# Retuning when the guest work in the spare PSUM accumulator is queued, ranked and held, and when the residual tile counts as loaded

A Trainium2 kernel in Tile, reviewed for correctness before it was run.

## The reference

~~~python
import numpy as np
import jax
import jax.numpy as jnp
def _softmax(x, axis=-1):
    return jax.nn.softmax(x, axis=axis)
def _gelu(x):
    return jax.nn.gelu(x, approximate=True)
def _silu(x):
    return jax.nn.silu(x)
def _sigmoid(x):
    return jax.nn.sigmoid(x)
def _layernorm(x, axis=-1, eps=1e-5):
    m = jnp.mean(x, axis=axis, keepdims=True)
    v = jnp.var(x, axis=axis, keepdims=True)
    return (x - m) / jnp.sqrt(v + eps)
def _scatter_add(tgt, idx, src, axis=0):
    return tgt.at[idx].add(src)
def _segment_sum(src, seg, n):
    return jax.ops.segment_sum(src, seg, n)
kernel_name = 'mk_conv_preact_d2_conv_nchw192_b24503'
def setup_inputs(seed: int = 0):
    np.random.seed(seed)
    _w = jnp.asarray
    def _rec_inputs():
        import jax
        import jax.numpy as jnp
        _gk = jax.random.key(seed)
        x = -0.0001538 + 1 * jax.random.normal(jax.random.fold_in(_gk, 1), (8, 192, 64, 64), jnp.float32)
        return x
    x = _rec_inputs()
    def _L0_conv_setup():
        import jax, jax.numpy as jnp
        import numpy as np
        B, C, H, W = (8, 192, 64, 64)
        RED = 8
        CR = C // RED
        def prelu(x, a):
            return jnp.where(x >= 0, x, a * x)
        def conv1x1(x, w, b):
            return jnp.einsum('bchw,oc->bohw', x, w) + b[None, :, None, None]
        key = jax.random.key(seed)
        ks = jax.random.split(key, 7)
        scale1 = 1.0 / np.sqrt(C)
        return {'x': jax.random.normal(ks[0], (B, C, H, W), dtype=jnp.float32), 'w1': jax.random.uniform(ks[1], (CR, C), jnp.float32, -scale1, scale1), 'b1': jnp.zeros((CR,), jnp.float32), 'a1': jnp.full((1,), 0.25, jnp.float32), 'w2': jax.random.uniform(ks[2], (CR, C), jnp.float32, -scale1, scale1), 'b2': jnp.zeros((CR,), jnp.float32), 'a2': jnp.full((1,), 0.25, jnp.float32), 'wa': jax.random.uniform(ks[3], (C, C), jnp.float32, -scale1, scale1), 'ba': jnp.zeros((C,), jnp.float32), 'aa': jnp.full((1,), 0.25, jnp.float32)}
    _L0_conv_all = _L0_conv_setup()
    _L0_conv_in = {k: v for k, v in _L0_conv_all.items() if k in ('w1', 'b1', 'a1', 'w2', 'b2', 'a2', 'wa', 'ba', 'aa', )}
    del _L0_conv_all
    def _L1_conv_setup():
        import jax, jax.numpy as jnp
        import numpy as np
        CHANNEL = 192
        FILTERS = (1, 3, 3, 3, 1)
        N_LAYERS = 4
        INIT_SCALE = 10.0
        def _logits_cumulative(logits, ms, bs, fs):
            for i in range(N_LAYERS):
                logits = jnp.einsum('cij,cjn->cin', jax.nn.softplus(ms[i]), logits) + bs[i]
                if i < N_LAYERS - 1:
                    logits = logits + jnp.tanh(fs[i]) * jnp.tanh(logits)
            return logits
        key = jax.random.key(seed)
        keys = jax.random.split(key, 16)
        x = jax.random.normal(keys[0], (16, CHANNEL, 64, 64), dtype=jnp.float32)
        scale = INIT_SCALE ** (1.0 / N_LAYERS)
        inp = {'x': x}
        for i in range(N_LAYERS):
            f_in, f_out = (FILTERS[i], FILTERS[i + 1])
            init = float(np.log(np.expm1(1.0 / scale / f_out)))
            inp[f'm{i}'] = jnp.full((CHANNEL, f_out, f_in), init, dtype=jnp.float32)
            inp[f'b{i}'] = jax.random.uniform(keys[1 + i], (CHANNEL, f_out, 1), minval=-0.5, maxval=0.5, dtype=jnp.float32)
            if i < N_LAYERS - 1:
                inp[f'f{i}'] = jnp.zeros((CHANNEL, f_out, 1), dtype=jnp.float32)
        return inp
    _L1_conv_all = _L1_conv_setup()
    _L1_conv_in = {k: v for k, v in _L1_conv_all.items() if k in ('m0', 'm1', 'm2', 'm3', 'b0', 'b1', 'b2', 'b3', 'f0', 'f1', 'f2', )}
    del _L1_conv_all
    return {
        "x": x,
        "L0_conv_w1": _L0_conv_in["w1"],
        "L0_conv_b1": _L0_conv_in["b1"],
        "L0_conv_a1": _L0_conv_in["a1"],
        "L0_conv_w2": _L0_conv_in["w2"],
        "L0_conv_b2": _L0_conv_in["b2"],
        "L0_conv_a2": _L0_conv_in["a2"],
        "L0_conv_wa": _L0_conv_in["wa"],
        "L0_conv_ba": _L0_conv_in["ba"],
        "L0_conv_aa": _L0_conv_in["aa"],
        "L1_conv_m0": _L1_conv_in["m0"],
        "L1_conv_m1": _L1_conv_in["m1"],
        "L1_conv_m2": _L1_conv_in["m2"],
        "L1_conv_m3": _L1_conv_in["m3"],
        "L1_conv_b0": _L1_conv_in["b0"],
        "L1_conv_b1": _L1_conv_in["b1"],
        "L1_conv_b2": _L1_conv_in["b2"],
        "L1_conv_b3": _L1_conv_in["b3"],
        "L1_conv_f0": _L1_conv_in["f0"],
        "L1_conv_f1": _L1_conv_in["f1"],
        "L1_conv_f2": _L1_conv_in["f2"],
    }
def reference(x, L0_conv_w1, L0_conv_b1, L0_conv_a1, L0_conv_w2, L0_conv_b2, L0_conv_a2, L0_conv_wa, L0_conv_ba, L0_conv_aa, L1_conv_m0, L1_conv_m1, L1_conv_m2, L1_conv_m3, L1_conv_b0, L1_conv_b1, L1_conv_b2, L1_conv_b3, L1_conv_f0, L1_conv_f1, L1_conv_f2):
    import jax
    import jax.numpy as jnp
    def _L0_conv_ref(x, w1, b1, a1, w2, b2, a2, wa, ba, aa):
        import jax, jax.numpy as jnp
        import numpy as np
        B, C, H, W = (8, 192, 64, 64)
        RED = 8
        CR = C // RED
        def prelu(x, a):
            return jnp.where(x >= 0, x, a * x)
        def conv1x1(x, w, b):
            return jnp.einsum('bchw,oc->bohw', x, w) + b[None, :, None, None]
        b, c, h, w = x.shape
        hw = h * w
        q = prelu(conv1x1(x, w1, b1), a1)
        k = prelu(conv1x1(x, w2, b2), a2)
        v = prelu(conv1x1(x, wa, ba), aa)
        q = q.reshape(b, -1, hw).transpose(0, 2, 1)
        k = k.reshape(b, -1, hw)
        score = jax.nn.softmax(jnp.einsum('bnc,bcm->bnm', q, k), axis=2)
        v = v.reshape(b, c, hw).transpose(0, 2, 1)
        out = jnp.einsum('bnm,bmc->bnc', score, v)
        return out.transpose(0, 2, 1).reshape(b, c, h, w)
    def _L1_conv_ref(x, m0, m1, m2, m3, b0, b1, b2, b3, f0, f1, f2):
        import jax, jax.numpy as jnp
        import numpy as np
        CHANNEL = 192
        FILTERS = (1, 3, 3, 3, 1)
        N_LAYERS = 4
        INIT_SCALE = 10.0
        def _logits_cumulative(logits, ms, bs, fs):
            for i in range(N_LAYERS):
                logits = jnp.einsum('cij,cjn->cin', jax.nn.softplus(ms[i]), logits) + bs[i]
                if i < N_LAYERS - 1:
                    logits = logits + jnp.tanh(fs[i]) * jnp.tanh(logits)
            return logits
        ms = (m0, m1, m2, m3)
        bs = (b0, b1, b2, b3)
        fs = (f0, f1, f2)
        B, C, H, W = x.shape
        xr = jnp.transpose(x, (1, 0, 2, 3)).reshape(C, 1, -1)
        lower = _logits_cumulative(xr - 0.5, ms, bs, fs)
        upper = _logits_cumulative(xr + 0.5, ms, bs, fs)
        sign = jax.lax.stop_gradient(-jnp.sign(lower + upper))
        likelihood = jnp.abs(jax.nn.sigmoid(sign * upper) - jax.nn.sigmoid(sign * lower))
        likelihood = jnp.maximum(likelihood, 1e-06)
        likelihood = likelihood.reshape(C, B, H, W)
        return jnp.transpose(likelihood, (1, 0, 2, 3))
    def _gn(v, G=32, eps=1e-5):
        B_, C_, H_, W_ = v.shape
        g = v.reshape(B_, G, C_ // G, H_, W_)
        m = jnp.mean(g, axis=(2, 3, 4), keepdims=True)
        s = jnp.var(g, axis=(2, 3, 4), keepdims=True)
        return ((g - m) / jnp.sqrt(s + eps)).reshape(v.shape)
    def _ln_c(v, eps=1e-6):
        m = jnp.mean(v, axis=1, keepdims=True)
        s = jnp.var(v, axis=1, keepdims=True)
        return (v - m) / jnp.sqrt(s + eps)
    def _ln_t(v, eps=1e-5):
        m = jnp.mean(v, axis=-1, keepdims=True)
        s = jnp.var(v, axis=-1, keepdims=True)
        return (v - m) / jnp.sqrt(s + eps)
    def _to_tokens(v):
        B_, C_, H_, W_ = v.shape
        return v.reshape(B_, C_, H_ * W_).transpose(0, 2, 1)
    def _from_tokens(t, like):
        B_, C_, H_, W_ = like.shape
        return t.transpose(0, 2, 1).reshape(B_, C_, H_, W_)
    x = x + _L0_conv_ref(_gn(x), L0_conv_w1, L0_conv_b1, L0_conv_a1, L0_conv_w2, L0_conv_b2, L0_conv_a2, L0_conv_wa, L0_conv_ba, L0_conv_aa)
    x = x + _L1_conv_ref(_gn(x), L1_conv_m0, L1_conv_m1, L1_conv_m2, L1_conv_m3, L1_conv_b0, L1_conv_b1, L1_conv_b2, L1_conv_b3, L1_conv_f0, L1_conv_f1, L1_conv_f2)
    return x
_drawn_inputs = setup_inputs
def setup_inputs(seed=0):
    import zlib
    import numpy as np
    out = dict(_drawn_inputs(seed))
    spreads = {'L0_conv_b1': (0.0, 2.0),
     'L0_conv_b2': (0.0, 2.0),
     'L0_conv_ba': (0.0, 0.1),
     'L1_conv_m0': (-1.5790714025497437, 0.6),
     'L1_conv_m1': (-1.5790714025497437, 0.6),
     'L1_conv_m2': (-1.5790714025497437, 0.6),
     'L1_conv_m3': (-0.2813340127468109, 0.6),
     'L1_conv_f0': (0.0, 2.0),
     'L1_conv_f1': (0.0, 2.0),
     'L1_conv_f2': (0.0, 2.0)}
    factors = {'L1_conv_b0': 200.0, 'L1_conv_b1': 176.301, 'L1_conv_b2': 200.0, 'L1_conv_b3': 196.094}
    for name, (base, spread) in spreads.items():
        noise = np.random.default_rng([zlib.crc32(name.encode()), seed]).standard_normal(out[name].shape)
        drawn = base * np.exp(spread * noise) if base else spread * noise
        out[name] = jnp.asarray(drawn.astype(out[name].dtype))
    for name, factor in factors.items():
        out[name] = (out[name] * factor).astype(out[name].dtype)
    return out
~~~

## The kernel before

This version deadlocked:

~~~text
DeadlockException: Deadlock detected!
Tile o0_1_5_5951 (needed by I-6000, InstActivation from kernel.py::606) is waiting for a slot of tag 'o0' of pool 'work' (bufs=1); all of that tag's slots are held by o0_1_4_5510.
Tile sc_1_6_4_6033 (needed by I-6035, InstMatmult from kernel.py::572) is waiting for a slot of tag 'sc' of pool 'ps_sc' (bufs=1); all of that tag's slots are held by sc_1_6_3_6009.
If the tiles on a line above must be live at the same time, raise bufs= for their tag or give some of them another tag.
  line 957, in kernel: with _tile.TileContext(nc) as tc:
~~~

~~~python
from collections import deque
from contextlib import ExitStack
import concourse.bass as bass
import concourse.tile as tile
from concourse import mybir
from concourse.masks import make_identity
from concourse._compat import with_exitstack
F32 = mybir.dt.float32
AF = mybir.ActivationFunctionType
ALU = mybir.AluOpType
AX = mybir.AxisListType
PSUM = bass.MemoryType.PSUM
@with_exitstack
def kernel_body(
    ctx: ExitStack,
    tc: tile.TileContext,
    x: bass.AP,
    w1t: bass.AP,
    b1: bass.AP,
    a1: bass.AP,
    w2t: bass.AP,
    b2: bass.AP,
    a2: bass.AP,
    wat: bass.AP,
    ba: bass.AP,
    aa: bass.AP,
    m0: bass.AP,
    m1: bass.AP,
    m2: bass.AP,
    m3: bass.AP,
    c0: bass.AP,
    c1: bass.AP,
    c2: bass.AP,
    c3: bass.AP,
    f0: bass.AP,
    f1: bass.AP,
    f2: bass.AP,
    out: bass.AP,
):
    nc = tc.nc
    B, C, H, W = x.shape
    N = H * W
    CR = w1t.shape[1]
    F = 512
    NB = N // F
    NC = NB // 2
    P = F // 2
    NP = 2 * NC
    R = C // 3
    STEPS = 16
    IMG = NB * STEPS
    LEAD = STEPS + 6
    ORDER = (0, 2, 1, 3)
    last = B * IMG
    xv = x.rearrange("b (r g) y z -> b r g (y z)", g=3)
    ov = out.rearrange("b (r g) y z -> b r g (y z)", g=3)
    const = ctx.enter_context(tc.tile_pool(name="const", bufs=1))
    xpool = ctx.enter_context(tc.tile_pool(name="xpool", bufs=3))
    xin = ctx.enter_context(tc.tile_pool(name="xin", bufs=1))
    vpool = ctx.enter_context(tc.tile_pool(name="vpool", bufs=1))
    fold = ctx.enter_context(tc.tile_pool(name="fold", bufs=1))
    kpool = ctx.enter_context(tc.tile_pool(name="kpool", bufs=2))
    work = ctx.enter_context(tc.tile_pool(name="work", bufs=1))
    small = ctx.enter_context(tc.tile_pool(name="small", bufs=2))
    dens = ctx.enter_context(tc.tile_pool(name="dens", bufs=1))
    ps_sc = ctx.enter_context(tc.tile_pool(name="ps_sc", bufs=1, space=PSUM))
    ps_mx = ctx.enter_context(tc.tile_pool(name="ps_mx", bufs=1, space=PSUM))
    ps_b = ctx.enter_context(tc.tile_pool(name="ps_b", bufs=1, space=PSUM))
    turns = []
    for i in range(2):
        turn = ps_b.tile([128, 2, F], F32, tag=f"b{i}", name=f"b{i}")
        turns.append(turn)
    ctx.enter_context(tc.manual_schedule())
    def load(t, b, c, n):
        for s in range(2):
            at = s * N // 2 + c * n
            nc.sync.dma_start(out=t[R * s : R * s + R], in_=xv[b, :, :, at : at + n])
    bufs = []
    for i in range(17):
        buf = dens.tile([128, 2 * F], F32, tag=f"d{i}", name=f"d{i}")
        bufs.append(buf)
    xi = {}
    spare = []
    for i in range(4):
        t = xin.tile([128, 3, P], F32, tag=f"xi{i}", name=f"xi{i}")
        spare.append(t)
    free = {"xi": 4, "xc": 3}
    def visit(b, d, what):
        free["xi"] -= 1
        t = xi[what, b, d] = spare.pop(0)
        load(t, b, d, P)
    def leave(b, d, what):
        if what == "first":
            return
        free["xi"] += 1
        spare.append(xi.pop((what, b, d)))
    for d in range(NP):
        xi["first", 0, d] = bufs[3 + d][:, 0 : 3 * P].rearrange("p (g n) -> p g n", g=3)
        load(xi["first", 0, d], 0, d, P)
    ident = const.tile([128, 128], F32, name="ident")
    make_identity(nc, ident)
    gavg = const.tile([128, 128], F32, name="gavg")
    gq = gavg.rearrange("p (s a b) -> p s a b", s=2, b=2)
    idq = ident.rearrange("p (s a b) -> p s a b", s=2, b=2)
    gs = bufs[2][:, 0 : R // 2]
    nc.vector.tensor_tensor(gs, idq[:, 0, :, 0], idq[:, 0, :, 1], ALU.add)
    nc.vector.tensor_tensor(gs, gs, idq[:, 1, :, 0], ALU.add)
    nc.vector.tensor_tensor(gs, gs, idq[:, 1, :, 1], ALU.add)
    nc.vector.tensor_scalar(gs, gs, 0.25, None, ALU.mult)
    for s in range(2):
        for i in range(2):
            nc.vector.tensor_copy(gq[:, s, :, i], gs)
    slope = const.tile([128, 3], F32, name="slope")
    for i, a in enumerate((a1, a2, aa)):
        nc.scalar.dma_start(out=slope[:, i : i + 1], in_=a.partition_broadcast(128))
    nslope = const.tile([128, 3], F32, name="nslope")
    nc.vector.tensor_scalar(nslope, slope, -1.0, None, ALU.mult)
    w1r = const.tile([128, 3, 128], F32, name="w1r")
    w2r = const.tile([128, 3, 128], F32, name="w2r")
    wa_sb = const.tile([128, 3, C], F32, name="wa_sb")
    bq = const.tile([128, 2], F32, name="bq")
    bk = const.tile([128, 2], F32, name="bk")
    ba_row = const.tile([128, C], F32, name="ba_row")
    one_row = const.tile([128, 128], F32, name="one_row")
    for t in (w1r, w2r, bq, ba_row, one_row):
        nc.vector.memset(t, 0.0)
    nc.vector.memset(one_row[0:1], 1.0)
    nc.vector.memset(one_row[R : R + 1], 1.0)
    nc.vector.tensor_reduce(out=bk[:, 0:1], in_=ident[:, CR::32], axis=AX.X, op=ALU.add)
    for k in range(4):
        nc.scalar.dma_start(out=bq[32 * k : 32 * k + CR, 0:1], in_=b1.unsqueeze(1))
        nc.scalar.dma_start(out=bk[32 * k : 32 * k + CR, 0:1], in_=b2.unsqueeze(1))
    for t in (bq, bk):
        nc.vector.tensor_scalar(t[:, 1:2], t[:, 0:1], -1.0, None, ALU.mult)
    st = bufs[0]
    s1 = st[:, 0 : 3 * CR].rearrange("p (g o) -> p g o", g=3)
    s2 = st[:, 3 * CR : 6 * CR].rearrange("p (g o) -> p g o", g=3)
    sa = st[:, 6 * CR : 6 * CR + 3 * C].rearrange("p (g o) -> p g o", g=3)
    sb = st[:, 6 * CR + 3 * C : 6 * CR + 4 * C]
    for s in range(2):
        p = slice(R * s, R * s + R)
        nc.scalar.dma_start(out=s1[p], in_=w1t.rearrange("(r g) o -> r g o", g=3))
        nc.scalar.dma_start(out=s2[p], in_=w2t.rearrange("(r g) o -> r g o", g=3))
        nc.scalar.dma_start(out=sa[p], in_=wat.rearrange("(r g) o -> r g o", g=3))
        nc.scalar.dma_start(out=sb[R * s : R * s + 1], in_=ba.unsqueeze(0))
    for k in range(4):
        at = slice(32 * k, 32 * k + CR)
        nc.vector.tensor_copy(w1r[:, :, at], s1)
        p = slice(R * (k % 2), R * (k % 2) + R)
        nc.vector.tensor_copy(w2r[p, :, at], s2[p])
    for g in range(3):
        nc.vector.tensor_copy(
            wa_sb[:, g, :].rearrange("p (h r) -> p h r", h=3),
            sa[:, g, :].rearrange("p (r h) -> p h r", h=3),
        )
    for s in range(2):
        p = slice(R * s, R * s + 1)
        nc.vector.tensor_copy(
            ba_row[p].rearrange("p (h r) -> p h r", h=3),
            sb[p].rearrange("p (r h) -> p h r", h=3),
        )
    negmax = const.tile([128, 4, 128], F32, name="negmax")
    nc.gpsimd.memset(negmax, 0.0)
    mm = const.tile([128, 3, 24], F32, name="mm")
    cb = const.tile([128, 3, 10], F32, name="cb")
    ff = const.tile([128, 3, 9], F32, name="ff")
    for src, dst, at, n in (
        (m0, mm, 0, 3), (m1, mm, 3, 9), (m2, mm, 12, 9), (m3, mm, 21, 3),
        (c0, cb, 0, 3), (c1, cb, 3, 3), (c2, cb, 6, 3), (c3, cb, 9, 1),
        (f0, ff, 0, 3), (f1, ff, 3, 3), (f2, ff, 6, 3),
    ):
        for s in range(2):
            nc.scalar.dma_start(
                out=dst[R * s : R * s + R, :, at : at + n],
                in_=src.rearrange("(r g) i j -> r g (i j)", g=3),
            )
    wsp = const.tile([128, 3, 24], F32, name="wsp")
    tf = const.tile([128, 3, 9], F32, name="tf")
    la = const.tile([128, 3, 3], F32, name="la")
    lb = const.tile([128, 3, 3], F32, name="lb")
    lc = const.tile([128, 3, 9], F32, name="lc")
    sp = bufs[1][:, 0:432].rearrange("p (a g n) -> p a g n", a=6, g=3)
    e = sp[:, 0]
    nc.vector.scalar_tensor_tensor(e, mm, -1.0, mm, ALU.mult, ALU.max)
    nc.scalar.activation(e, e, AF.Exp, scale=-1.0)
    d = sp[:, 1]
    nc.vector.tensor_scalar(d, e, 2.0, None, ALU.add)
    nc.vector.reciprocal(d, d)
    s = sp[:, 2]
    nc.vector.tensor_tensor(s, e, d, ALU.mult)
    z = sp[:, 3]
    nc.vector.tensor_tensor(z, s, s, ALU.mult)
    p = sp[:, 4]
    nc.vector.tensor_scalar(p, z, 1.0 / 15.0, None, ALU.mult)
    for k in (13.0, 11.0, 9.0, 7.0, 5.0, 3.0):
        nc.vector.scalar_tensor_tensor(p, p, 1.0 / k, z, ALU.add, ALU.mult)
    nc.vector.scalar_tensor_tensor(p, p, 1.0, s, ALU.add, ALU.mult)
    nc.vector.tensor_scalar(d, mm, 0.0, None, ALU.max)
    nc.vector.scalar_tensor_tensor(wsp, p, 2.0, d, ALU.mult, ALU.add)
    nc.scalar.activation(tf, ff, AF.Tanh)
    q = sp[:, 5, :, 0:3]
    nc.vector.tensor_copy(lb, cb[:, :, 3:6])
    for j in range(3):
        w1j = wsp[:, :, 3 + j : 12 : 3]
        nc.vector.tensor_tensor(
            lc[:, :, j::3], w1j, tf[:, :, j : j + 1].to_broadcast([128, 3, 3]), ALU.mult
        )
        nc.vector.tensor_tensor(
            q, w1j, cb[:, :, j : j + 1].to_broadcast([128, 3, 3]), ALU.mult
        )
        nc.vector.tensor_tensor(lb, lb, q, ALU.add)
        dst = q if j else la
        nc.vector.tensor_tensor(
            dst, w1j, wsp[:, :, j : j + 1].to_broadcast([128, 3, 3]), ALU.mult
        )
        if j:
            nc.vector.tensor_tensor(la, la, q, ALU.add)
    wx = const.tile([128, 3, 2, 3], F32, name="wx")
    bx = const.tile([128, 2, 3, 2, 3], F32, name="bx")
    nc.vector.tensor_copy(wx[:, :, 0, :], wsp[:, :, 0:3])
    nc.vector.tensor_copy(wx[:, :, 1, :], la)
    for i, k in enumerate((-0.5, 0.5)):
        nc.vector.scalar_tensor_tensor(
            bx[:, i, :, 0, :], wsp[:, :, 0:3], k, cb[:, :, 0:3], ALU.mult, ALU.add
        )
        nc.vector.scalar_tensor_tensor(bx[:, i, :, 1, :], la, k, lb, ALU.mult, ALU.add)
    due = {}
    now = [0]
    def at(t, fn, cost=0.0, act=0.0, pe=0.0):
        due.setdefault(max(t, now[0]), []).append((fn, cost, act, pe))
    credit = {"DVE": 0.0, "ACT": 0.0}
    units = deque()
    jobs = []
    guest = [0, 0]
    stream = [False]
    loads = deque()
    def job(make, hold, rank=3, banks=1, cols=0):
        jobs.append((rank, make, hold, banks, cols))
        jobs.sort(key=lambda j: j[0])
    def misc():
        return turns[(now[0] // STEPS + 1) % 2]
    scratch = []
    for k, cols in (("a", F), ("b", 2 * C)):
        pair = []
        for i in range(2):
            u = work.tile([128, cols], F32, tag=f"pr{k}{i}", name=f"pr{k}{i}")
            pair.append(u)
        scratch.append(pair)
    ready = [0, 0]
    def start_job(t):
        p = t % STEPS
        for n, (rank, make, hold, banks, cols) in enumerate(jobs):
            if stream[0] and (p < 3 or p + hold >= STEPS):
                continue
            at_ = [i for i in range(2) if guest[i] <= t]
            if len(at_) < banks:
                if rank < 2:
                    return
                continue
            k = [i for i in (1, 0) if ready[i] <= t and scratch[i][0].shape[1] >= cols]
            if cols and not k:
                continue
            del jobs[n]
            pm = misc()
            for i in at_[:banks]:
                guest[i] = t + hold + 1
            if cols:
                ready[k[0]] = t + 2
            parts = make(pm if banks == 2 else pm[:, at_[0], :], scratch[k[0]] if cols else None)
            for i, fn, cost, act, pe in parts:
                at(t + i, fn, cost, act, pe)
            return
    def request(kind, fn):
        loads.append((kind, fn))
    def run_due(t):
        todo = due.get(t, [])
        i = 0
        while i < len(todo):
            fn, cost, act, pe = todo[i]
            fn()
            credit["DVE"] += pe - cost
            credit["ACT"] += pe - act
            i += 1
        due.pop(t, None)
    def work_off(t, rate):
        now[0] = t
        run_due(t)
        start_job(t)
        run_due(t)
        held = set()
        for kind, fn in list(loads):
            if kind == "xi":
                room = free["xi"] - max(0, 2 - sum(k[0] == "q" for k in xi))
            else:
                room = free["xc" if kind == "xc" else "xi"]
            if room > 0 and kind not in held:
                loads.remove((kind, fn))
                fn()
            else:
                held.add(kind)
        density_step(t, rate)
    stats = {}
    norms = {}
    def norm_stat(key, k, src):
        if key not in stats:
            stats[key] = small.tile(
                [128, 24, 6], F32, tag="st", bufs=2, name=f"st_{key[0]}_{key[1]}"
            )
        nc.vector.bn_stats(stats[key][:, k, :], src)
    def norm_end(key, n, t, then=None):
        nm = f"{key[0]}_{key[1]}"
        cell = {}
        def first():
            mv = cell["mv"] = small.tile([128, 2], F32, tag="mv", name=f"mv_{nm}")
            nc.vector.bn_aggr(mv, stats.pop(key)[:, 0:n, :])
        def mean():
            pm = cell["pm"]
            nc.tensor.matmul(pm[:, 0:2], lhsT=gavg, rhs=cell["mv"], start=True, stop=True)
        def second():
            mv, pm = cell["mv"], cell["pm"]
            res = cell["res"] = small.tile([128, 2], F32, tag="nrm", bufs=4, name=f"nrm_{nm}")
            nc.vector.tensor_copy(res, pm[:, 0:2])
            dv = cell["dv"] = small.tile([128, 2], F32, tag="dv", name=f"dv_{nm}")
            nc.vector.tensor_tensor(dv[:, 0:1], mv[:, 0:1], res[:, 0:1], ALU.subtract)
            nc.vector.tensor_tensor(dv[:, 0:1], dv[:, 0:1], dv[:, 0:1], ALU.mult)
            nc.vector.tensor_copy(dv[:, 1:2], dv[:, 0:1])
        def variance():
            pm = cell["pm"]
            nc.tensor.matmul(pm[:, 2:4], lhsT=gavg, rhs=cell["dv"], start=True, stop=True)
        def third():
            res, pm = cell["res"], cell["pm"]
            ve = cell["ve"] = small.tile([128, 1], F32, tag="ve", name=f"ve_{nm}")
            nc.vector.tensor_tensor(ve, res[:, 1:2], pm[:, 2:3], ALU.add)
            nc.vector.tensor_scalar(ve, ve, 1e-5, None, ALU.add)
            at(now[0] + 1, root, 0.0, 2.8)
            at(now[0] + 2, fourth, 1.5)
        def root():
            sq = cell["sq"] = small.tile([128, 1], F32, tag="sq", name=f"sq_{nm}")
            nc.scalar.activation(sq, cell["ve"], AF.Sqrt)
        def fourth():
            res, ve, sq = cell["res"], cell["ve"], cell["sq"]
            rq = small.tile([128, 1], F32, tag="rq", name=f"rq_{nm}")
            nc.vector.reciprocal(rq, sq)
            nc.vector.tensor_tensor(rq, rq, ve, ALU.mult)
            nc.vector.tensor_tensor(rq, rq, sq, ALU.add)
            nc.vector.tensor_scalar(rq, rq, 0.5, None, ALU.mult)
            nc.vector.reciprocal(res[:, 1:2], rq)
            norms[key] = res
            if key[1] == 1:
                nmr = small.tile([128, 1], F32, tag="nmr", name=f"nmr_{nm}")
                nc.vector.scalar_tensor_tensor(
                    nmr, res[:, 0:1], -1.0, res[:, 1:2], ALU.mult, ALU.mult
                )
                wn = small.tile([128, 3, 2, 3], F32, tag="wn", name=f"wn_{nm}")
                nc.vector.tensor_scalar(wn, wx, res[:, 1:2], None, ALU.mult)
                bn = small.tile([128, 2, 3, 2, 3], F32, tag="bn", name=f"bn_{nm}")
                for i in range(2):
                    nc.vector.scalar_tensor_tensor(
                        bn[:, i].rearrange("p a b c -> p (a b c)"),
                        wx.rearrange("p a b c -> p (a b c)"), nmr,
                        bx[:, i].rearrange("p a b c -> p (a b c)"), ALU.mult, ALU.add,
                    )
                norms[key] = wn, bn
            if then:
                then()
        def make(pm, _):
            cell["pm"] = pm
            return [
                (0, mean, 0.0, 0.0, 0.4), (1, second, 0.8, 0.0, 0.0),
                (2, variance, 0.0, 0.0, 0.4), (3, third, 0.4, 0.0, 0.0),
            ]
        at(t, first, 0.4)
        at(t + 1, lambda: job(make, 3, 1 if key[1] else 3))
    wf = {}
    def weights(b, then):
        res = norms[b, 0]
        cell = {}
        def scale():
            for k, src, n in (("q", w1r, 2), ("k", w2r, 1), ("v", wa_sb, 1)):
                d = wf[k, b] = fold.tile(
                    [128, 3, src.shape[2]], F32, tag=f"w{k}", bufs=n, name=f"w{k}_{b}"
                )
                nc.scalar.activation(d, src, AF.Copy, scale=res[:, 1:2])
            mb = cell["mb"] = fold.tile([128, 128], F32, tag="mb", name=f"mb_{b}")
            nc.vector.tensor_copy(mb, res[:, 0:1].to_broadcast([128, 128]))
        def products():
            pf = cell["pf"]
            p = slice(0, R)
            for g in range(3):
                nc.tensor.matmul(
                    pf[:, 0:2], lhsT=wf["q", b][p, g, :], rhs=res[p, 0:2],
                    start=g == 0, stop=g == 2,
                )
            for g in range(3):
                nc.tensor.matmul(
                    pf[:, 2:4], lhsT=wf["k", b][:, g, :], rhs=res[:, 0:2],
                    start=g == 0, stop=g == 2,
                )
            for g in range(3):
                nc.tensor.matmul(
                    pf[:, 4 : 4 + C], lhsT=cell["mb"][p], rhs=wf["v", b][p, g, :],
                    start=g == 0, stop=g == 2,
                )
        def offsets():
            pf = cell["pf"]
            for k, src, at_, n in (("bq", bq, 0, 2), ("bk", bk, 2, 1)):
                d = wf[k, b] = fold.tile([128, 2], F32, tag=k, bufs=n, name=f"{k}_{b}")
                nc.vector.tensor_tensor(
                    d[:, 0:1], src[:, 0:1], pf[:, at_ : at_ + 1], ALU.subtract
                )
                nc.vector.tensor_scalar(d[:, 1:2], d[:, 0:1], -1.0, None, ALU.mult)
            d = wf["ba", b] = fold.tile([128, C], F32, tag="ba", name=f"ba_{b}")
            nc.vector.tensor_tensor(d, ba_row, pf[:, 4 : 4 + C], ALU.subtract)
            then()
        at(now[0] + 1, scale, 0.3, 2.0)
        def make(pf, _):
            cell["pf"] = pf
            return [(0, products, 0.0, 0.0, 2.0), (1, offsets, 1.0, 0.0, 0.0)]
        at(now[0] + 3, lambda: job(make, 1))
    kt = {}
    vt = {}
    vtiles = []
    for i in range(NC + 2):
        v = vpool.tile([128, 2, 4, C + 1], F32, tag=f"v{i}", name=f"v{i}")
        nc.gpsimd.memset(v[:, :, :, C : C + 1], 1.0)
        vtiles.append(v)
    qt = {}
    def prelu(dst, src, bias, nslope, u):
        def first():
            for i, sign in enumerate((1.0, -1.0)):
                b_ = bias[:, i : i + 1] if bias is not None else 0.0
                nc.scalar.activation(u[i], src, AF.Relu, bias=b_, scale=sign)
        def last():
            nc.vector.scalar_tensor_tensor(dst, u[1], nslope, u[0], ALU.mult, ALU.add)
        return first, last
    def keys(b, d, what, done):
        t = xi[what, b, d]
        def make(pk, u):
            if b not in kt:
                kt[b] = kpool.tile([128, N // 4], F32, tag="k", name=f"k_{b}")
            for g in range(3):
                nc.tensor.matmul(
                    pk[:, 0:P], lhsT=wf["k", b][:, g, :], rhs=t[:, g, :],
                    start=g == 0, stop=g == 2,
                )
            done()
            c, h = divmod(d, 2)
            p = slice(64 * (c % 2), 64 * (c % 2) + 64)
            at_ = (c // 2) * F + h * P
            first, last = prelu(
                kt[b][p, at_ : at_ + P], pk[p, 0:P], wf["bk", b][p], nslope[p, 1:2],
                [x[p, 0:P] for x in u],
            )
            return [
                (0, lambda: None, 0.0, 0.0, 1.3), (1, first, 0.0, 0.9, 0.0),
                (2, last, 0.45, 0.0, 0.0),
            ]
        job(make, d % 2, cols=P)
    def queries(b, d, what, done):
        t = xi[what, b, d]
        c, h = divmod(d, 2)
        def make(pq, u):
            if (b, c) not in qt:
                qt[b, c] = work.tile([128, 2, F], F32, tag="q", bufs=2, name=f"q_{b}_{c}")
            for g in range(3):
                for s in range(2):
                    p = slice(R * s, R * s + R)
                    nc.tensor.matmul(
                        pq[:, s, 0:P], lhsT=wf["q", b][p, g, :], rhs=t[p, g, :],
                        start=g == 0, stop=g == 2,
                    )
            done()
            first, last = prelu(
                qt[b, c][:, :, h * P : h * P + P], pq[:, :, 0:P], wf["bq", b], nslope[:, 0:1],
                [x[:, 0:F].rearrange("p (s n) -> p s n", s=2) for x in u],
            )
            return [
                (0, lambda: None, 0.0, 0.0, 1.4), (1, first, 0.0, 1.4, 0.0),
                (2, last, 0.75, 0.0, 0.0),
            ]
        job(make, h, 1 if c == 1 else 2, 2, F)
    def values(b, d, k, what, done):
        t = xi[what, b, d]
        c, h = divmod(d, 2)
        def make(pv, u):
            if (b, c) not in vt:
                vt[b, c] = vtiles.pop(0)
            v = vt[b, c][:, :, 2 * h + k, 0:C]
            for g in range(4):
                for s in range(2):
                    p = slice(R * s, R * s + R)
                    nc.tensor.matmul(
                        pv[:, s, 0:C],
                        lhsT=t[p, g, k * 128 : k * 128 + 128] if g < 3 else one_row[p],
                        rhs=wf["v", b][p, g, :] if g < 3 else wf["ba", b][p],
                        start=g == 0, stop=g == 3,
                    )
            done()
            first, last = prelu(
                v, pv[:, :, 0:C], None, nslope[:, 2:3],
                [x[:, 0 : 2 * C].rearrange("p (s n) -> p s n", s=2) for x in u],
            )
            return [
                (0, lambda: None, 0.0, 0.0, 1.4), (1, first, 0.0, 1.1, 0.0),
                (2, last, 0.62, 0.0, 0.0),
            ]
        job(make, k, 3, 2, 2 * C)
    rowmax = {}
    def tile_of(q, n, j):
        a = (n % 2) * 256 + (j % 2) * 128
        return q[:, j // 2, a : a + 128]
    def max_step(m):
        b, n, i = m // IMG, m % IMG // STEPS, m % STEPS
        if b >= B:
            return
        if i == 0:
            rowmax[b, n] = small.tile([128, 4, 4], F32, tag="rm", bufs=3, name=f"rm_{b}_{n}")
        odd = (m - LEAD) % STEPS < STEPS // 2
        j, k = divmod((i - (LEAD + (0 if odd else 8))) % STEPS, 2)
        k = 2 * k + odd
        sc = ps_mx.tile([128, 2, F], F32, tag="mx", name=f"mx_{b}_{n}_{i}")
        for s in range(2):
            g = 2 * (k % 2) + s
            r = slice(32 * g, 32 * g + CR)
            u = (k // 2) * F
            nc.tensor.matmul(
                sc[:, s, :], lhsT=tile_of(qt[b, n // 2], n, j)[r], rhs=kt[b][r, u : u + F],
                start=True, stop=True,
            )
        nc.vector.tensor_reduce(
            out=rowmax[b, n][:, j, k : k + 1], in_=sc, axis=AX.XY, op=ALU.max
        )
        if i == STEPS - 1:
            max_end(b, n)
    def max_end(b, n):
        rm = small.tile([128, 4], F32, tag="rn", name=f"rn_{b}_{n}")
        nm = negmax
        cell = {}
        def collect():
            nc.vector.tensor_reduce(
                out=rm, in_=rowmax.pop((b, n)), axis=AX.X, op=ALU.max, negate=True
            )
            nc.vector.tensor_copy(nm[:, :, CR::32], rm.unsqueeze(2).to_broadcast([128, 4, 4]))
        def turn():
            pt = cell["pt"]
            for t in range(4):
                nc.tensor.transpose(pt[:, t * 128 : (t + 1) * 128], nm[:, t, :], ident)
        def add():
            u = (n % 2) * 256
            q = qt[b, n // 2][:, :, u : u + 256]
            nc.vector.tensor_tensor(
                q, q, cell["pt"].rearrange("p (s t) -> p s t", s=2), ALU.add
            )
        def make(pt, _):
            cell["pt"] = pt
            return [(0, turn, 0.0, 0.0, 0.8), (1, add, 0.7, 0.0, 0.0)]
        at(now[0], collect, 0.4)
        at(now[0] + 1, lambda: job(make, 2, 0))
    ex = {}
    acc = {}
    xc = {}
    loaded = {}
    def scores(t):
        b, n, p = t // IMG, t % IMG // STEPS, t % STEPS
        sc = ps_sc.tile([128, 2, F], F32, tag="sc", name=f"sc_{b}_{n}_{p}")
        e = ex[t] = work.tile([128, 2, F], F32, tag="e", bufs=2, name=f"e_{b}_{n}_{p}")
        u = (n % 2) * 256
        for s in range(2):
            g = 2 * (p // 8) + s
            r = slice(32 * g, 32 * g + CR + 1)
            k = (p % 8) * 128
            nc.tensor.matmul(
                sc[:, s, :], lhsT=kt[b][r, k : k + 128], rhs=qt[b, n // 2][r, :, u : u + 256],
                start=True, stop=True,
            )
        return lambda: nc.scalar.activation(e, sc, AF.Exp)
    def attend(t):
        b, n, p = t // IMG, t % IMG // STEPS, t % STEPS
        if p == 0:
            acc[b, n] = turns[(b * NB + n) % 2].rearrange("p a (j c) -> p (a j) c", j=2)
        a, e = acc[b, n], ex.pop(t)
        v = vt[b, ORDER[p // 4]]
        for s in range(2):
            for j in range(4):
                nc.tensor.matmul(
                    a[:, j, 0 : C + 1], lhsT=e[:, s, j * 128 : j * 128 + 128],
                    rhs=v[:, s, p % 4, :],
                    start=p == 0 and s == 0 and j % 2 == 0, stop=p == STEPS - 1 and s == 1,
                    skip_group_check=True,
                )
        if n == NB - 1 and p % 4 == 3:
            vtiles.append(v)
        if p == STEPS - 1:
            finish(b, n, t)
    def finish(b, n, t):
        a = acc.pop((b, n))
        rc = small.tile([128, 4], F32, tag="rc", name=f"rc_{b}_{n}")
        o = [
            work.tile([128, 3, 2, R], F32, tag=f"o{k}", name=f"o{k}_{b}_{n}") for k in range(2)
        ]
        cell = {}
        def invert():
            nc.vector.reciprocal(rc, a[:, :, C])
        def evacuate(k):
            for j in (k, k + 2):
                nc.scalar.activation(
                    o[k][:, :, j // 2, :], a[:, j, 0:C].rearrange("p (g r) -> p g r", g=3),
                    AF.Copy, scale=rc[:, j : j + 1],
                )
        def turn():
            po = cell["po"]
            for k in range(2):
                for g in range(3):
                    nc.tensor.transpose(
                        po[:, g, k * 128 : k * 128 + 128],
                        o[k][:, g].rearrange("p s r -> p (s r)"), ident,
                    )
        u = slice((n % 4) * 256, (n % 4) * 256 + 256)
        def residual():
            xcc = xc[b, n // 4]
            nc.vector.tensor_tensor(xcc[:, :, u], xcc[:, :, u], cell["po"][:, 0:3, :], ALU.add)
            at(now[0] + 1, stat, 1.3)
        def stat():
            for g in range(3):
                norm_stat((b, 1), 3 * n + g, xc[b, n // 4][:, g, u])
            if n == NB - 1:
                norm_end((b, 1), 3 * NB, now[0] + 1, lambda: density(b))
        def make(po, _):
            cell["po"] = po.rearrange("p a (j c) -> p (a j) c", j=2)
            return [(0, turn, 0.0, 0.0, 1.3), (1, residual, 1.0, 0.0, 0.0)]
        def begin():
            if now[0] >= loaded.get((b, n // 4), 2 * last):
                if n < NB - 1:
                    job(make, 2, 1, 2)
                else:
                    job(make, 1, 0, 2)
            else:
                at(now[0] + 1, begin)
        at(t + 1, invert, 0.2)
        for k in range(2):
            at(t + 2 + k, lambda k=k: evacuate(k), 0.0, 0.85)
        at(t + 4, begin)
    ACT_RATE = 2.9
    COST = {"DVE": 1.22, "ACT": 1.23, "TANH": 1.05}
    zs = {}
    class Unit:
        def __init__(self, b, c, g, s):
            self.key = b, c, g, s
            self.at = {}
            self.buf = {}
            self.todo = {"DVE": deque(), "ACT": deque()}
            self.left = {"l": 6, "t": 9, "z": 1}
            self.held = {"l": 0, "t": 0, "z": 0}
            add = self.add
            for i in range(3):
                add("ACT", ("t", 0, i), [], self.tanh0, makes="t")
                add("ACT", ("l", 1, i), [], self.linear, makes="l")
            for i in range(3):
                for j in range(3):
                    add(
                        "DVE", ("mix", i, j), [("t", 0, j), ("l", 1, i)], self.mix,
                        frees=("t", 0, j) if i == 2 else None,
                    )
                add("ACT", ("t", 1, i), [("mix", i, 2)], self.tanh, makes="t")
            for i in range(3):
                add("DVE", ("gate", 1, i), [("t", 1, i)], self.gate, frees=("t", 1, i))
            for i in range(3):
                add("ACT", ("l", 2, i), [("gate", 1, 0)], self.scaled, makes="l")
                for j in (1, 2):
                    add("DVE", ("add", 2, i, j), [("gate", 1, j), ("l", 2, i)], self.more)
                add("ACT", ("t", 2, i), [("add", 2, i, 2)], self.tanh, makes="t")
            for i in range(3):
                add("DVE", ("gate", 2, i), [("t", 2, i)], self.gate, frees=("t", 2, i))
            add("ACT", ("l", 3, 0), [("gate", 2, 0)], self.scaled, makes="z")
            for j in (1, 2):
                add("DVE", ("add", 3, 0, j), [("gate", 2, j), ("l", 3, 0)], self.more)
        def add(self, eng, name, after, fn, makes=None, frees=None):
            self.todo[eng].append((name, after, fn, makes, frees))
        def name(self, k):
            return "_".join(str(i) for i in (*k, *self.key))
        def take(self, k, kind):
            self.left[kind] -= 1
            self.held[kind] += 1
            self.buf[k] = bufs.pop(0)
            if kind == "z":
                zs[self.key] = self.buf[k]
        def give(self, k):
            self.held[k[0]] -= 1
            bufs.append(self.buf[k])
        def src(self):
            b, c, g, s = self.key
            return xc[b, c][:, g, :]
        def tanh0(self, k):
            b, c, g, s = self.key
            wn, bn = norms[b, 1]
            i = k[2]
            nc.scalar.activation(
                self.buf[k], self.src(), AF.Tanh, bias=bn[:, s, g, 0, i : i + 1],
                scale=wn[:, g, 0, i : i + 1],
            )
        def linear(self, k):
            b, c, g, s = self.key
            wn, bn = norms[b, 1]
            i = k[2]
            nc.scalar.activation(
                self.buf[k], self.src(), AF.Identity, bias=bn[:, s, g, 1, i : i + 1],
                scale=wn[:, g, 1, i : i + 1],
            )
        def tanh(self, k):
            nc.scalar.activation(self.buf[k], self.buf["l", k[1], k[2]], AF.Tanh)
        def scaled(self, k):
            g = self.key[2]
            n, i = k[1], k[2]
            w = 3 + 9 * (n - 1) + 3 * i
            nc.scalar.activation(
                self.buf[k], self.buf["l", n - 1, 0], AF.Identity,
                bias=cb[:, g, 3 * n + i : 3 * n + i + 1], scale=wsp[:, g, w : w + 1],
            )
        def stt(self, dst, src, factor):
            nc.vector.scalar_tensor_tensor(dst, src, factor, dst, ALU.mult, ALU.add)
        def mix(self, k):
            g, i, j = self.key[2], k[1], k[2]
            self.stt(self.buf["l", 1, i], self.buf["t", 0, j], lc[:, g, 3 * i + j : 3 * i + j + 1])
        def gate(self, k):
            g, n, i = self.key[2], k[1], k[2]
            f = 3 * n + i
            self.stt(self.buf["l", n, i], self.buf["t", n, i], tf[:, g, f : f + 1])
        def more(self, k):
            g, n, i, j = self.key[2], *k[1:]
            w = 3 + 9 * (n - 1) + 3 * i + j
            self.stt(self.buf["l", n, i], self.buf["l", n - 1, j], wsp[:, g, w : w + 1])
            if (n, i, j) == (2, 2, 2):
                for q in range(3):
                    self.give(("l", 1, q))
            if (n, j) == (3, 2):
                for q in range(3):
                    self.give(("l", 2, q))
                b, c, g, s = self.key
                if s == 1:
                    ending(b, c, g)
        def need(self):
            most = dict(self.left, t=max(0, min(self.left["t"], 1 - self.held["t"])))
            return sum(most.values())
        def step(self, eng, t, older):
            todo = self.todo[eng]
            while todo and credit[eng] > 0:
                name, after, fn, makes, frees = todo[0]
                if any(self.at.get(a, t) >= t for a in after if eng == "ACT" or a[0] in "lt"):
                    return
                if makes and len(bufs) <= sum(u.need() for u in older) + len(endings):
                    return
                todo.popleft()
                if makes:
                    self.take(name, makes)
                fn(name)
                self.at[name] = t
                if frees:
                    self.give(frees)
                credit[eng] -= COST["TANH" if name[0] == "t" and name[1] else eng]
    def density_step(t, rate):
        credit["DVE"] = min(credit["DVE"] + rate, 2 * rate)
        act = ACT_RATE if t < last else rate
        credit["ACT"] = min(credit["ACT"] + act, act)
        for eng in ("ACT", "DVE"):
            for n in range(min(3, len(units))):
                units[n].step(eng, t, list(units)[:n])
        while units and not units[0].todo["DVE"]:
            units.popleft()
    def density(b):
        for c in range(2):
            for g in range(3):
                for s in range(2):
                    units.append(Unit(b, c, g, s))
    endings = []
    def ending(b, c, g):
        z = [zs.pop((b, c, g, i)) for i in range(2)]
        cell = {}
        def total():
            if not bufs:
                at(now[0] + 1, total)
                return
            endings.pop()
            t = now[0]
            s = cell["s"] = bufs.pop(0)
            nc.gpsimd.tensor_tensor(s, z[0], z[1], ALU.add)
            at(t + 2, signs, 0.0, 1.1)
            at(t + 4, sigmoids, 0.0, 4.7)
            at(t + 6, size, 0.0, 1.1)
            at(t + 7, store, 1.3)
        def signs():
            s = cell["s"]
            nc.scalar.activation(s, s, AF.Sign, scale=-1.0)
            for i in range(2):
                nc.gpsimd.tensor_tensor(z[i], z[i], s, ALU.mult)
            bufs.append(s)
        def sigmoids():
            for i in range(2):
                nc.scalar.activation(z[i], z[i], AF.Sigmoid)
            nc.gpsimd.tensor_tensor(z[0], z[1], z[0], ALU.subtract)
            bufs.append(z[1])
        def size():
            nc.scalar.activation(z[0], z[0], AF.Abs)
        def store():
            x_ = xc[b, c][:, g, :]
            nc.vector.scalar_tensor_tensor(x_, z[0], 1e-6, x_, ALU.max, ALU.add)
            bufs.append(z[0])
            for i in range(2):
                k = i * N // 2 + c * 2 * F
                nc.sync.dma_start(
                    out=ov[b, :, g, k : k + 2 * F], in_=x_[R * i : R * i + R]
                )
            if g == 2:
                xc.pop((b, c))
                free["xc"] += 1
        endings.append(0)
        at(now[0] + 1, total)
    def flat(t, k):
        return t.rearrange("p g n -> p (g n)")[:, k * 3 * P // 2 : (k + 1) * 3 * P // 2]
    def look(b, d, t, then):
        def begin():
            visit(b, d, "st")
            for k in range(2):
                at(now[0] + 3 + k, lambda k=k: stat(k), 0.55)
        def stat(k):
            norm_stat((b, 0), 2 * d + k, flat(xi["st", b, d], k))
            if k == 1:
                leave(b, d, "st")
                then()
        at(t, lambda: request("xi", begin))
    def use(b, d, what, t, k, q, v, after=0):
        left = [k + q + 2 * v]
        def done():
            left[0] -= 1
            if not left[0]:
                leave(b, d, what)
        def begin():
            if what != "first":
                visit(b, d, what)
            at(max(now[0] + 4, after), work)
        def work():
            if q:
                queries(b, d, what, done)
            if k:
                keys(b, d, what, done)
            if v:
                for i in range(2):
                    values(b, d, i, what, done)
        if what == "first":
            at(t, work)
        else:
            at(t, lambda: request("q" if q else "xi", begin))
    def prepare(b, t):
        seen = []
        def then():
            seen.append(0)
            if len(seen) == NP:
                norm_end((b, 0), 2 * NP, now[0] + 1, lambda: weights(b, normed))
        def normed():
            for i, c in enumerate(ORDER):
                for h in range(2):
                    what = "kv" if i < 2 else "k"
                    use(b, 2 * c + h, what, max(now[0], t + 30 + 6 * (2 * i + h)), 1, 0, i < 2)
            for h in range(2):
                use(b, h, "q", t + 92, 0, 1, 0, t + 97)
        for d in range(NP):
            look(b, d, t + 2 + 3 * d, then)
        for i in (2, 3):
            for h in range(2):
                use(b, 2 * ORDER[i] + h, "v", t + 98 + 7 * i + 3 * h, 0, 0, 1, t + 105 + 5 * i)
        for h in range(2):
            use(b, 2 + h, "q", t + 122, 0, 1, 0, t + IMG)
    def within(b, t):
        for d in range(4 if b else 2, NP):
            at_ = t + 32 * (d // 2 - 1)
            use(b, d, "q" if b else "first", at_ - 6 if b else at_, 0, 1, 0, at_)
        for c in range(2):
            def fetch(c=c):
                free["xc"] -= 1
                t = xpool.tile([128, 3, 2, F], F32, tag="xc", name=f"xc_{b}_{c}")
                for i in range(2):
                    load(t[:, :, i, :], b, 2 * c + i, F)
                xc[b, c] = t.rearrange("p g a n -> p g (a n)")
                loaded[b, c] = now[0] + 4
            at(t + 64 * c + 6, lambda fetch=fetch: request("xc", fetch))
    for d in range(NP):
        for k in range(2):
            norm_stat((0, 0), 2 * d + k, flat(xi["first", 0, d], k))
    def settle():
        while jobs or any(k <= now[0] + 8 for k in due):
            work_off(now[0], 0.0)
            now[0] += 1
    norm_end((0, 0), 2 * NP, 0, lambda: weights(0, lambda: None))
    settle()
    for d in range(NP):
        use(0, d, "first", now[0], 1, d < 2, 0)
    settle()
    for d in range(NP):
        use(0, d, "first", now[0], 0, 0, 1)
    for m in range(LEAD):
        max_step(m)
        work_off(now[0], 0.0)
        now[0] += 1
    settle()
    assert not due and not loads
    now[0] = 0
    guest[:] = 0, 0
    ready[:] = 0, 0
    stream[0] = True
    RATE = 4.15
    scores(0)()
    for t in range(last):
        b = t // IMG
        if t % IMG == 0:
            within(b, t)
            if b + 1 < B:
                prepare(b + 1, t)
        now[0] = t
        run = scores(t + 1) if t + 1 < last else None
        max_step(t + LEAD)
        if run:
            run()
        attend(t)
        work_off(t, RATE - 1.215)
    t = last
    while due or units or jobs or loads:
        work_off(t, RATE)
        t += 1
def kernel(**inputs):
    import numpy as _np
    import concourse.bacc as _bacc
    import concourse.tile as _tile
    from concourse import mybir as _mybir
    from concourse.bass_utils import run_bass_kernel_spmd as _run
    given = [
        ("x", inputs["x"]),
        ("w1t", inputs["L0_conv_w1"].T),
        ("b1", inputs["L0_conv_b1"]),
        ("a1", inputs["L0_conv_a1"]),
        ("w2t", inputs["L0_conv_w2"].T),
        ("b2", inputs["L0_conv_b2"]),
        ("a2", inputs["L0_conv_a2"]),
        ("wat", inputs["L0_conv_wa"].T),
        ("ba", inputs["L0_conv_ba"]),
        ("aa", inputs["L0_conv_aa"]),
    ]
    for name in ("m0", "m1", "m2", "m3", "b0", "b1", "b2", "b3", "f0", "f1", "f2"):
        given.append((f"den_{name}", inputs[f"L1_conv_{name}"]))
    nc = _bacc.Bacc("TRN2", target_bir_lowering=False, num_devices=1)
    arrays, args = {}, []
    for name, a in given:
        a = _np.ascontiguousarray(a)
        arrays[f"in_{name}_dram"] = a
        args.append(nc.dram_tensor(f"in_{name}_dram", a.shape, _mybir.dt.from_np(a.dtype), kind="ExternalInput").ap())
    shape, dtype = (inputs["x"].shape, "float32")
    dt = _mybir.dt.from_np(_np.dtype(dtype))
    args.append(nc.dram_tensor("out_0_dram", shape, dt, kind="ExternalOutput").ap())
    with _tile.TileContext(nc) as tc:
        kernel_body(tc, *args)
    r = _run(nc, [arrays], core_ids=[0])
    return r.results[0]["out_0_dram"]
~~~

## The change

The change removes the slot deadlock on `o0`, where the attention result of block 4 was still waiting for its residual tile when block 5 was evacuated. The finish job now holds its banks for one step instead of two, so it may start as late as phase 14. The second query half drops to rank 2, so the group norm that starts the density work runs earlier, and the residual tile counts as loaded three steps after its fetch. Together these should get every finish job out before the next block needs `o0` and `o1`.

~~~diff
--- before.py
+++ after.py
@@ -477,9 +477,9 @@
             return [
                 (0, lambda: None, 0.0, 0.0, 1.4), (1, first, 0.0, 1.4, 0.0),
                 (2, last, 0.75, 0.0, 0.0),
             ]
-        job(make, h, 1 if c == 1 else 2, 2, F)
+        job(make, h, 1 if d == 2 else 2, 2, F)
     def values(b, d, k, what, done):
         t = xi[what, b, d]
         c, h = divmod(d, 2)
         def make(pv, u):
@@ -629,12 +629,9 @@
             cell["po"] = po.rearrange("p a (j c) -> p (a j) c", j=2)
             return [(0, turn, 0.0, 0.0, 1.3), (1, residual, 1.0, 0.0, 0.0)]
         def begin():
             if now[0] >= loaded.get((b, n // 4), 2 * last):
-                if n < NB - 1:
-                    job(make, 2, 1, 2)
-                else:
-                    job(make, 1, 0, 2)
+                job(make, 1, 1 if n < NB - 1 else 0, 2)
             else:
                 at(now[0] + 1, begin)
         at(t + 1, invert, 0.2)
         for k in range(2):
@@ -879,9 +876,9 @@
                 t = xpool.tile([128, 3, 2, F], F32, tag="xc", name=f"xc_{b}_{c}")
                 for i in range(2):
                     load(t[:, :, i, :], b, 2 * c + i, F)
                 xc[b, c] = t.rearrange("p g a n -> p g (a n)")
-                loaded[b, c] = now[0] + 4
+                loaded[b, c] = now[0] + 3
             at(t + 64 * c + 6, lambda fetch=fetch: request("xc", fetch))
     for d in range(NP):
         for k in range(2):
             norm_stat((0, 0), 2 * d + k, flat(xi["first", 0, d], k))
~~~

## The check

The check is the build for the chip, then a run in the instruction-level simulator with its race detector on. The run must end, and the outputs must be finite and agree with the reference within bounds. The ways it can end:

A. it passes
B. a data race: two accesses to the same memory (SBUF, PSUM or DRAM) that nothing orders, a PSUM bank conflict among them
C. a semaphore race: a wait that different increments can meet, or an increment or clear that is not ordered with a wait and can change what the wait sees
D. deadlock or hang: instructions wait on each other for ever, whether the build finds the cycle, the simulator stops, or the run times out
E. NaN or inf turns up in an output or on the way
F. wrong values: finite, but they differ from the reference by more than the check allows
G. a read of memory that was never written or still holds another tile's data, or an access out of bounds
H. the build refuses the kernel: no space, an operand or instruction that the hardware rules do not allow, or a check of the builder such as low-precision accumulation
I. the chip stops the program with an error

## The review, before the run

Sizes: NB=8, STEPS=16, IMG=128, LEAD=22. PE, ACT and DVE each follow emission order. `turns[n % 2]` accumulates block n, and the other pair is lent to jobs through `misc()`.

**The old deadlock.** `finish(1,4)` ends at t=207. With the new hold of 1 its job must start by phase 14, t=222. The next chance is t=227, after the matmul of `sc_1_6_4` has been emitted, which is the cycle in the message.
- The start depends on `xc(0,0)` being returned. With query d=3 at rank 2, the norm job starts near 136 and `density(0)` near 141.
- Stepping the credits and the 17 buffers by hand, the sixth unit ends near 205 and its store runs near 213. `loaded` becomes about 216, and both banks are free then.
- The margin is about six steps. Under the old ranks and holds readiness comes out near 220 or later, which fits the reported failure.
- Later images have nearly the same phase but less slack, so a deadlock there is not excluded.

**Finish hold 1.** `residual` reads the bank at start+1. A start at phase 14 reads at phase 15, before the next block's `attend`. Safe.

**Query d=3 at rank 2.** It starts near T+13 and is needed by `max_step` at T+26. Query d=2 starts near T+5 and is needed at T+10. Safe.

**`loaded + 3`.** This only moves emission. Tile still orders the DMA before the add.

**Guest jobs with hold 0: least trusted.** `keys` passes `d % 2`, `queries` passes `h` and `values` passes `k` as `hold`. All three read their PSUM in part `(1, first, ...)`, one step after the matmuls.
- The guard is `p + hold >= STEPS`, so hold 0 may start at p=15. Its read is then emitted at p=0 of the next block. The main loop calls `attend(t)` before `work_off(t)`, and that `attend` starts accumulating in the very pair that was lent.

Does such a start happen? Image 0, preparing image 1:
- Finish at 51, weights at 53, `normed` at 54, and the jobs for d=0 and d=1 queue at 58.
- t=58: the max job takes bank 0 until 61. t=59: keys d0 on bank 1. t=60: keys d1 on bank 1 until 62, scratch `a` until 62.
- t=62 (p=14): values d0 k0 takes both banks, hold 0, free at 63, scratch `b` until 64.
- t=63 (p=15): values d0 k1 has hold 1 and is skipped. Values d1 k0 has hold 0, both banks are free and scratch `a` is ready, so it starts.
- Its `misc()` is `turns[(63//16+1)%2]`, which is `turns[0]`. `attend(64)` is block 4, also `turns[0]`.
- The matmuls with `start=p == 0 and s == 0 and j % 2 == 0` overwrite `pv[:, s, 0:C]`. By the PSUM page of the Trainium skill, a first matmul clears the bank's bits and overwrites.
- Only then does `first` run its Relu pair. The 256 tokens of that job receive partial attention sums instead of projected values.

The same trace puts values d4 k0 at t=79 and values d7 k0 at t=127, both p=15. That is up to 768 of 4096 tokens in the next image.

Tile orders each access as emitted, so there is no race and no cycle. The numbers are finite and wrong. A score spread of several units over the keys makes the softmax peaked, so rows that favour those tokens move visibly.

**A late value job.** Values d7 k1 (hold 1) is squeezed out at 143 and starts near 149. `attend(143)` already reads that quarter of `vt[1, 3]`, a persistent tile that still holds image 0's finite data.

**Checked and safe.** Keys for chunks 0 and 2 are done by 89 and needed at 106; chunks 1 and 3 by 110, needed at 112. The prelu scratch is guarded by `ready = t + 2`. The ones column of each `v` is never overwritten. `q` slots are reused only after their last scores. The operand shapes are unchanged, and the previous build got as far as the slot check.

Chances: A 5, B 2, C 1, D 18, E 2, F 68, G 2, H 1, I 1.
Forecast: F

## The result

The version gave wrong values.

~~~text
output 0 (8, 192, 64, 64): relative error 2.755e-02 (under 2e-2 is asked for); farthest at (2, 171, 39, 36): 0.4967042803764343 for 1.2942780256271362
~~~

## The repair

A later version passed the same check. Against the failing version:

~~~diff
--- before.py
+++ after.py
@@ -290,7 +290,7 @@
         held = set()
         for kind, fn in list(loads):
             if kind == "xi":
-                room = free["xi"] - max(0, 2 - sum(k[0] == "q" for k in xi))
+                room = free["xi"] - max(0, 2 - sum(k[0] in "qv" for k in xi))
             else:
                 room = free["xc" if kind == "xc" else "xi"]
             if room > 0 and kind not in held:
@@ -425,13 +425,15 @@
         nc.gpsimd.memset(v[:, :, :, C : C + 1], 1.0)
         vtiles.append(v)
     qt = {}
-    def prelu(dst, src, bias, nslope, u):
+    made = set()
+    def prelu(name, dst, src, bias, nslope, u):
         def first():
             for i, sign in enumerate((1.0, -1.0)):
                 b_ = bias[:, i : i + 1] if bias is not None else 0.0
                 nc.scalar.activation(u[i], src, AF.Relu, bias=b_, scale=sign)
         def last():
             nc.vector.scalar_tensor_tensor(dst, u[1], nslope, u[0], ALU.mult, ALU.add)
+            made.add(name)
         return first, last
     def keys(b, d, what, done):
         t = xi[what, b, d]
@@ -448,7 +450,7 @@
             p = slice(64 * (c % 2), 64 * (c % 2) + 64)
             at_ = (c // 2) * F + h * P
             first, last = prelu(
-                kt[b][p, at_ : at_ + P], pk[p, 0:P], wf["bk", b][p], nslope[p, 1:2],
+                ("k", b, d), kt[b][p, at_ : at_ + P], pk[p, 0:P], wf["bk", b][p], nslope[p, 1:2],
                 [x[p, 0:P] for x in u],
             )
             return [
@@ -471,14 +473,14 @@
                     )
             done()
             first, last = prelu(
-                qt[b, c][:, :, h * P : h * P + P], pq[:, :, 0:P], wf["bq", b], nslope[:, 0:1],
+                ("q", b, d), qt[b, c][:, :, h * P : h * P + P], pq[:, :, 0:P], wf["bq", b], nslope[:, 0:1],
                 [x[:, 0:F].rearrange("p (s n) -> p s n", s=2) for x in u],
             )
             return [
                 (0, lambda: None, 0.0, 0.0, 1.4), (1, first, 0.0, 1.4, 0.0),
                 (2, last, 0.75, 0.0, 0.0),
             ]
-        job(make, h, 1 if d == 2 else 2, 2, F)
+        job(make, h, 0 if d == 2 else 2, 2, F)
     def values(b, d, k, what, done):
         t = xi[what, b, d]
         c, h = divmod(d, 2)
@@ -497,14 +499,14 @@
                     )
             done()
             first, last = prelu(
-                v, pv[:, :, 0:C], None, nslope[:, 2:3],
+                ("v", b, d, k), v, pv[:, :, 0:C], None, nslope[:, 2:3],
                 [x[:, 0 : 2 * C].rearrange("p (s n) -> p s n", s=2) for x in u],
             )
             return [
                 (0, lambda: None, 0.0, 0.0, 1.4), (1, first, 0.0, 1.1, 0.0),
                 (2, last, 0.62, 0.0, 0.0),
             ]
-        job(make, k, 3, 2, 2 * C)
+        job(make, k, 1 if what == "v" else 3, 2, 2 * C)
     rowmax = {}
     def tile_of(q, n, j):
         a = (n % 2) * 256 + (j % 2) * 128
@@ -518,6 +520,7 @@
         odd = (m - LEAD) % STEPS < STEPS // 2
         j, k = divmod((i - (LEAD + (0 if odd else 8))) % STEPS, 2)
         k = 2 * k + odd
+        assert ("q", b, n) in made and all(("k", b, d) in made for d in range(NP))
         sc = ps_mx.tile([128, 2, F], F32, tag="mx", name=f"mx_{b}_{n}_{i}")
         for s in range(2):
             g = 2 * (k % 2) + s
@@ -551,17 +554,19 @@
             nc.vector.tensor_tensor(
                 q, q, cell["pt"].rearrange("p (s t) -> p s t", s=2), ALU.add
             )
+            made.add(("max", b, n))
         def make(pt, _):
             cell["pt"] = pt
             return [(0, turn, 0.0, 0.0, 0.8), (1, add, 0.7, 0.0, 0.0)]
         at(now[0], collect, 0.4)
-        at(now[0] + 1, lambda: job(make, 2, 0))
+        at(now[0] + 1, lambda: job(make, 1, 0))
     ex = {}
     acc = {}
     xc = {}
     loaded = {}
     def scores(t):
         b, n, p = t // IMG, t % IMG // STEPS, t % STEPS
+        assert ("max", b, n) in made
         sc = ps_sc.tile([128, 2, F], F32, tag="sc", name=f"sc_{b}_{n}_{p}")
         e = ex[t] = work.tile([128, 2, F], F32, tag="e", bufs=2, name=f"e_{b}_{n}_{p}")
         u = (n % 2) * 256
@@ -580,6 +585,7 @@
             acc[b, n] = turns[(b * NB + n) % 2].rearrange("p a (j c) -> p (a j) c", j=2)
         a, e = acc[b, n], ex.pop(t)
         v = vt[b, ORDER[p // 4]]
+        assert ("v", b, 2 * ORDER[p // 4] + p % 4 // 2, p % 2) in made
         for s in range(2):
             for j in range(4):
                 nc.tensor.matmul(
@@ -845,7 +851,7 @@
         if what == "first":
             at(t, work)
         else:
-            at(t, lambda: request("q" if q else "xi", begin))
+            at(t, lambda: request("q" if what in "qv" else "xi", begin))
     def prepare(b, t):
         seen = []
         def then():
@@ -863,7 +869,7 @@
             look(b, d, t + 2 + 3 * d, then)
         for i in (2, 3):
             for h in range(2):
-                use(b, 2 * ORDER[i] + h, "v", t + 98 + 7 * i + 3 * h, 0, 0, 1, t + 105 + 5 * i)
+                use(b, 2 * ORDER[i] + h, "v", t + 100 + 4 * i + 2 * h, 0, 0, 1, t + 107 + 4 * i)
         for h in range(2):
             use(b, 2 + h, "q", t + 122, 0, 1, 0, t + IMG)
     def within(b, t):
~~~

## Which parts matter

Each of these was run through the same check:

- the repair without its part at lines 507 to 554 (from `job(make, k, 3, 2, 2 * C)`) of the failing version: was refused by the build ("AssertionError:  /   line 959, in kernel: kernel_body(tc, *args) /   line 911, in kernel_body: scores(0)()")
- the repair without its part at lines 558 to 565 (from `at(now[0] + 1, lambda: job(make, 2, 0))`) of the failing version: was refused by the build ("AssertionError:  /   line 960, in kernel: kernel_body(tc, *args) /   line 921, in kernel_body: max_step(t + LEAD)")
- the repair without its part at lines 583 to 866 (from `for s in range(2):`) of the failing version: passed the check

## Why

Two things in the failing code give finite, wrong values. Both are places where a read is emitted on the wrong side of a write. Tile then keeps exactly the order emitted, so no race is reported. The guard, the holds of these jobs and the value rank are the same before and after the change; the earlier build stopped at the deadlock, so wrong values could not show there. The counts below are by hand.

**Late value job.** `values` queues its jobs with rank 3: `job(make, k, 3, 2, 2 * C)`.
- Image 1, d=7, k=1 (hold 1) is queued at t=126. At t=127 it cannot start, because 15 + 1 reaches STEPS; d7 k0 starts instead.
- In the next block the banks go to finish at 131, q2 at 133, d6 k1 at 134, the norm at 136, max at 138 and q3 at 141. At 143 the job is skipped by the same rule.
- Finish takes 147, so the job starts at 149 and its `last` is emitted at 151.
- `attend(143)` is p=15, chunk 3, slice 3, which is exactly that job's output. It reads image 0's values, which are still in the persistent `vt` tile and finite, so nothing objects. Only block 0's rows use the stale slice; the next read is at 159.

**Value job started at p=15.** `p + hold >= STEPS` lets a hold-0 job start at p=15, while `first` reads its PSUM one step later.
- In the main loop `attend(t)` precedes `work_off(t)`. At p=0 `attend` starts accumulating in the very pair that was lent.
- By count, values d1 k0 start at 63, d4 k0 at 79 and d7 k0 at 127. Each makes 256 token values wrong for the whole of image 1.

**What the message supports.** Pixel (39, 36) is 2532 = 2048 + 484, hence block 484 // 256 = 1 of image 2. The late slice counted above touches block 0 only. The farthest point therefore leans towards the p=15 fault, or towards a longer delay in image 2, which was not traced. No run separates the two.

**The repair.**
- Rank 1 for `what == "v"` is aimed at the late job. The max job's hold of 1 instead of 2 frees its bank a step earlier. By the same count, d7 k0 and k1 then start at 134 and 135, in time for 142 and 143.
- `made` and the asserts cure nothing; they turn a late job into a build error.
- No part touches the rule that admits hold 0 at p=15. With the shorter max hold, weights start at 46 instead of 53 and the value jobs shift. The count up to t=143 shows one p=15 start (d4 k0 at 63) in place of three. That corruption is reduced by a change of phase. It is not removed, and the pass may rest on the bound. This is a hand count, not run in isolation.

**The runs on parts.**
- Without 507–554 the build stops at `scores(0)()`. That part contains `made.add(("max", b, n))`, so the assert in `scores` must fail. This says nothing about the value rank.
- Without 558–565 an assert in `max_step(t + LEAD)` fires: with the max hold back at 2, a query or key is not yet in `made` when the assert asks for it. The repaired schedule needs the shorter hold to satisfy this assert. It does not show that the failing version had late queries or keys. There, an unwritten part of a fresh `q` or `k` tile should have been refused as a bad read.
- Without 583–866 the check passes. The "q" queue for value loads, the new load times and the assert in `attend` are not needed for the pass. That run also lacked the assert, so it does not prove every value job was in time.
- The `room` line and rank 0 for `d == 2` were not removed separately.

**A direct cure** for the p=15 fault, not run: a hold of at least 1 for keys, queries and values, for example `max(1, k)`. It tightens the schedule, so the asserts must stay.

## On a chip

The same harm would occur on a chip: the wrong order is in the emitted program, so `attend` would read stale values and overwrite the lent PSUM before `first` reads it, with no error raised. This rests on the code, and for the overwrite on the Trainium skill's PSUM page, which says a group's first matmul overwrites its outputs.

## The review in hindsight

The letter was right, and the deciding step was sound: the review compared the part in which `first` reads PSUM with the guard `p + hold >= STEPS`, found that "hold 0 may start at p=15", and then looked at whether `attend(t)` or `work_off(t)` is emitted first. Counting jobs to concrete times such as t=63 made it more than a suspicion.

The real flaw is one of weight. "Values d7 k1 (hold 1) is squeezed out at 143 and starts near 149" is a second complete cause of wrong values, and it is the one the later version asserts against. The review left it as a side note that the tile "still holds image 0's finite data". It did not count which rows read it: block 0 only, since the next read is at 159. Setting the start of every value job against the p at which `attend` reads its slice would have put the two faults side by side.

## What to carry to other kernels

Where a kernel queues helper work by rank and hold on borrowed PSUM, check each job against two deadlines: its last PSUM read must be emitted before the owner's next first matmul, and its result before the first consumer. A hold shorter than the job's own read offset can break the first without any race, when the job starts at the end of the owner's idle block. Persistent tiles hide a miss of the second, because the stale data is written and finite; an assert on a produced-set at each consumer, as in the later version, makes lateness a build error. Such an assert says nothing about whether the data was clobbered on the way.
